# Transformer block: layer norms, ReLU attention, cosine/sine-weighted magnitude feed-forward

A Trainium2 kernel in raw Bass, and a series of changes to it. Each change is traced through the code, then its result is given.

The kernel normalises 2048 rows of x in four chunks, transposes them and projects K, Q and V, splitting K and Q into high and low float32r parts that DMAs replicate into `k_rep` and `q_rep`. Attention then runs four query chunks of 64 steps each: the tensor engine writes scores into three rotating PSUM pairs `sc`, scalar and vector each apply ReLU to half the heads into a four-slot `w_buf`, and the tensor engine multiplies by `v_sb` into `pv[0]` or `pv[1]`. Output projection, two further layer norms and the cosine/sine feed-forward of a finished chunk run as hooks inside the next pass, or after the last one, with gpsimd doing residual additions and sync storing results. Before and during the first pass the same eight PSUM banks also hold transposes and projections. Every cross-engine dependency is carried by an explicit semaphore count, and same-engine dependencies that need it are awaited too, for example through `Own`.

## The inputs

The reference program's inputs, by name, type and shape:

~~~text
L0_attn_x: float32 [1, 2048, 128]
L0_attn_w_qkv: float32 [128, 384]
L0_attn_w_out: float32 [128, 128]
L0_attn_b_out: float32 [128]
L0_attn_gamma: float32 [128]
L0_attn_beta: float32 [128]
L0_ffn_theta: float32 [128, 128]
L0_ffn_phi: float32 [128, 128]
L0_ffn_theta_noise: float32 [128, 128]
L0_ffn_phi_noise: float32 [128, 128]
~~~

## The kernel

This version passes the check below.

~~~python
import math
from contextlib import ExitStack
import concourse.bass as bass
from concourse import mybir
F32 = mybir.dt.float32
F32R = mybir.dt.float32r
ALU = mybir.AluOpType
ACT = mybir.ActivationFunctionType
P = 128
S, D, H = 2048, 128, 16
HD = D // H
NT = S // P
TPC = 4
NC = NT // TPC
CW = TPC * P
G = 4
HPG = H // G
VW = 32
STEPS = G * NT
W_STEPS = 4
WARM_UP = 12
PSUM_PAIRS = 3
LN_EPS = 1e-5
DEN_EPS = 1e-6 * math.sqrt(HD)
TWO_PI = 2 * math.pi
ROUND = 1.5 * 2.0**23
TWO_PI_PARTS = (6.28125, 0.0019340515136718750, TWO_PI - 6.28125 - 0.0019340515136718750)
PI_BELOW = 3.1415925
NORM_SEQ = 2
POST_SEQ = 6
class Own:
    def __init__(self, engine, sem, base=0):
        self.engine, self.sem, self.base, self.n = engine, sem, base, 0
    def __call__(self, instruction):
        self.n += 1
        instruction.then_inc(self.sem, 1)
        self.engine.wait_ge(self.sem, self.base + self.n)
def block_kernel(nc, x, w_qkv, w_out, b_out, gamma, beta, theta, phi, theta_noise, phi_noise, out):
    x_v = x.rearrange("o (p t) d -> p (o t) d", p=P)
    out_v = out.rearrange("o (p t) d -> p (o t) d", p=P)
    ctx = ExitStack()
    with ctx:
        def sb(name, shape, dt=F32):
            return ctx.enter_context(nc.sbuf_tensor(name, shape, dt))
        def sem(name):
            return ctx.enter_context(nc.semaphore(name))
        ident = sb("ident", [P, P])
        x_sb = sb("x_sb", [P, NT, D])
        xn = sb("xn", [P, NT, D])
        x_beta = sb("x_beta", [P, NT, D])
        xT = sb("xT", [P, NT * P])
        wqkv_sb = sb("wqkv_sb", [P, 3 * D])
        w3 = sb("w3", [P, 3, D])
        wout_sb = sb("wout_sb", [P, D])
        bout_b = sb("bout_b", [P, D])
        gamma_b = sb("gamma_b", [P, D])
        beta_b = sb("beta_b", [P, D])
        k_hi = sb("k_hi", [P, S], F32R)
        k_lo = sb("k_lo", [P, S], F32R)
        q_hi = sb("q_hi", [P, S], F32R)
        q_lo = sb("q_lo", [P, S], F32R)
        k_rep = sb("k_rep", [P, G, S], F32R)
        q_rep = sb("q_rep", [P, G, CW], F32R)
        v_sb = sb("v_sb", [P, NT, H, VW])
        w_buf = sb("w_buf", [P, W_STEPS, HPG, CW])
        pv_sb = sb("pv_sb", [P, CW])
        den = sb("den", [P, TPC, HPG])
        o_sb = sb("o_sb", [P, TPC, D])
        oT = sb("oT", [P, CW])
        y = sb("y", [P, TPC, D])
        z = sb("z", [P, TPC, D])
        x1 = sb("x1", [P, TPC, D])
        x1n = sb("x1n", [P, TPC, D])
        x1T = sb("x1T", [P, CW])
        sq = sb("sq", [P, 2, CW])
        x2 = sb("x2", [P, TPC, D])
        angles = sb("angles", [P, 4, D])
        turns = sb("turns", [P, 2, D])
        ffn_w = sb("ffn_w", [P, 2, D])
        stats = sb("stats", [P, NT, 6])
        mv = sb("mv", [P, NT, 2])
        inv_var = sb("inv_var", [P, NT])
        rstd = sb("rstd", [P, NT])
        stats_p = sb("stats_p", [P, TPC, 6])
        mv_p = sb("mv_p", [P, TPC, 2])
        iv_p = sb("iv_p", [P, TPC])
        spare = sb("spare", [P, 1])
        spare_act = sb("spare_act", [P, 1])
        rs_p = sb("rs_p", [P, TPC])
        sc = [ctx.enter_context(nc.psum_tensor(f"sc{i}", [P, 2, CW], F32)) for i in range(PSUM_PAIRS)]
        pv = [ctx.enter_context(nc.psum_tensor(f"pv{i}", [P, CW], F32)) for i in range(2)]
        xT_bank = [sc[0][:, 0, :], sc[0][:, 1, :], pv[1][:, :], pv[1][:, :]]
        k_bank = [sc[1][:, 0, :], sc[1][:, 1, :], pv[1][:, :], pv[1][:, :]]
        v_bank = [sc[2][:, 0, :], pv[0][:, :], pv[1][:, :], pv[1][:, :]]
        q_bank = [pv[0][:, :], pv[0][:, :], pv[1][:, :], pv[0][:, :]]
        x_loaded = [sem(f"x_loaded{c}") for c in range(NC)]
        wqkv_loaded = sem("wqkv_loaded")
        consts_loaded = sem("consts_loaded")
        angles_loaded = sem("angles_loaded")
        ident_zero = sem("ident_zero")
        ident_ready = sem("ident_ready")
        w3_ready = sem("w3_ready")
        v_pad = sem("v_pad")
        ln_own = sem("ln_own")
        var_ready = sem("var_ready")
        rstd_ready = sem("rstd_ready")
        xn_ready = sem("xn_ready")
        xT_done = sem("xT_done")
        xT_ready = sem("xT_ready")
        k_done = sem("k_done")
        q_done = sem("q_done")
        v_done = sem("v_done")
        k_hi_ready = sem("k_hi_ready")
        k_lo_ready = sem("k_lo_ready")
        q_hi_ready = sem("q_hi_ready")
        q_lo_ready = sem("q_lo_ready")
        v_ready = sem("v_ready")
        k0_loaded = [sem(f"k0_loaded{c}") for c in range(NC)]
        k_loaded = [None] + [sem(f"k_loaded{g}") for g in range(1, G)]
        q_first = sem("q_first")
        q_loaded = [sem(f"q_loaded{g}") for g in range(G)]
        xb_ready = sem("xb_ready")
        trig_own = sem("trig_own")
        angles_ready = sem("angles_ready")
        ffn_w_ready = sem("ffn_w_ready")
        scores = [sem("scores_act"), sem("scores_dve")]
        relu = [sem("relu_act"), sem("relu_dve")]
        pv_done = sem("pv_done")
        pv_out = sem("pv_out")
        pvT_done = sem("pvT_done")
        norm_own = sem("norm_own")
        normed = sem("normed")
        oT_done = sem("oT_done")
        oT_ready = sem("oT_ready")
        proj_done = sem("proj_done")
        post_own = sem("post_own")
        y_ready = sem("y_ready")
        iv_ready = sem("iv_ready")
        rs_ready = sem("rs_ready")
        z_ready = sem("z_ready")
        z_own = sem("z_own")
        x1_ready = sem("x1_ready")
        x1n_ready = sem("x1n_ready")
        x1T_done = sem("x1T_done")
        x1T_ready = sem("x1T_ready")
        real_done = sem("real_done")
        imag_done = sem("imag_done")
        sq_ready = sem("sq_ready")
        sum_ready = sem("sum_ready")
        abs_ready = sem("abs_ready")
        x2_ready = sem("x2_ready")
        stored = sem("stored")
        def chunk(c):
            return bass.ds(c * TPC, TPC)
        def row(v, d):
            return v[:, :].unsqueeze(1).to_broadcast([P, d, D])
        with nc.Block() as block:
            @block.sync
            def _(sp):
                def replicate_q(c, g):
                    for j in range(4):
                        src = q_lo if j % 2 else q_hi
                        sp.dma_start(
                            q_rep[j:P:4, g, :].bitcast(F32),
                            src[32 * g:32 * g + 32, bass.ds(c * CW, CW)].bitcast(F32),
                        ).then_inc(q_loaded[g], 16)
                def replicate_k(g, lo, n, done, parts=range(4)):
                    for j in parts:
                        src = k_lo if j // 2 else k_hi
                        sp.dma_start(
                            k_rep[j:P:4, g, lo:lo + n].bitcast(F32),
                            src[32 * g:32 * g + 32, lo:lo + n].bitcast(F32),
                        ).then_inc(done, 16)
                def store(c):
                    sp.wait_ge(x2_ready, c + 1)
                    sp.dma_start(out_v[:, chunk(c), :], x2[:, :, :]).then_inc(stored, 16)
                def next_queries(c, g):
                    if isinstance(c, int):
                        sp.wait_ge(q_lo_ready, c + 2)
                    for s in scores:
                        sp.wait_ge(s, STEPS * c + NT * (g + 1))
                    replicate_q(c + 1, g)
                sp.dma_start(x_sb[:, 0:TPC, :], x_v[:, 0:TPC, :]).then_inc(x_loaded[0], 16)
                sp.dma_start(wqkv_sb[:, :], w_qkv).then_inc(wqkv_loaded, 16)
                for c in range(1, NC):
                    sp.dma_start(x_sb[:, chunk(c), :], x_v[:, chunk(c), :]).then_inc(x_loaded[c], 16)
                for dst, src in ((bout_b, b_out), (gamma_b, gamma), (beta_b, beta)):
                    sp.dma_start(dst[:, :], src.partition_broadcast(P)).then_inc(consts_loaded, 16)
                sp.dma_start(wout_sb[:, :], w_out).then_inc(consts_loaded, 16)
                for n, src in enumerate((theta, phi, theta_noise, phi_noise)):
                    sp.dma_start(angles[:, n, :], src).then_inc(angles_loaded, 16)
                for c in range(NC):
                    sp.wait_ge(k_hi_ready, c + 1)
                    replicate_k(0, c * CW, CW, k0_loaded[c], (0, 1))
                    sp.wait_ge(k_lo_ready, c + 1)
                    replicate_k(0, c * CW, CW, k0_loaded[c], (2, 3))
                    if c == 0:
                        sp.wait_ge(q_lo_ready, 1)
                        for j in (1, 3):
                            sp.dma_start(q_rep[j:P:4, 0, :].bitcast(F32),
                                         q_lo[0:32, 0:CW].bitcast(F32)).then_inc(q_loaded[0], 16)
                for g in range(1, G):
                    replicate_q(0, g)
                    replicate_k(g, 0, S, k_loaded[g])
                for g in range(G):
                    next_queries(0, g)
                with sp.Fori(1, NC - 1) as c:
                    next_queries(c, 0)
                    next_queries(c, 1)
                    store(c - 1)
                    next_queries(c, 2)
                    next_queries(c, 3)
                store(NC - 2)
                store(NC - 1)
                sp.wait_ge(stored, 16 * NC)
            @block.gpsimd
            def _(pool):
                nc.gpsimd.memset(ident[:, :], 0.0).then_inc(ident_zero, 1)
                pool.wait_ge(ident_zero, 1)
                nc.gpsimd.affine_select(out=ident[:, :], in_=ident[:, :], compare_op=ALU.not_equal, fill=1.0,
                                        base=0, pattern=[[-1, P]], channel_multiplier=1).then_inc(ident_ready, 1)
                pool.wait_ge(wqkv_loaded, 16)
                for n in range(3):
                    src = wqkv_sb[:, :].rearrange("p (h c d) -> p c h d", h=H, c=3)[:, n]
                    nc.gpsimd.tensor_copy(w3[:, n, :].rearrange("p (h d) -> p h d", h=H), src).then_inc(w3_ready, 1)
                for g in range(G):
                    heads = slice(HPG * g, HPG * (g + 1))
                    nc.gpsimd.memset(v_sb[:, :, heads, HD + 1:VW], 0.0).then_inc(v_pad, 1)
                    nc.gpsimd.memset(v_sb[:, :, heads, HD:HD + 1], 1.0).then_inc(v_pad, 1)
                    if g == 0:
                        pool.wait_ge(q_hi_ready, 1)
                        for j in (0, 2):
                            pool.dma_start(q_rep[j:P:4, 0, :].bitcast(F32),
                                           q_hi[0:32, 0:CW].bitcast(F32)).then_inc(q_first, 16)
                pool.wait_ge(consts_loaded, 64)
                pool.wait_ge(xn_ready, NC)
                pool.wait_ge(xT_done, NC)
                for c in range(NC):
                    nc.gpsimd.tensor_tensor(xn[:, chunk(c), :], xn[:, chunk(c), :], row(bout_b, TPC),
                                            ALU.add).then_inc(xb_ready, 1)
                    nc.gpsimd.tensor_tensor(x_beta[:, chunk(c), :], x_sb[:, chunk(c), :], row(beta_b, TPC),
                                            ALU.add).then_inc(xb_ready, 1)
                def post(c):
                    pool.wait_ge(z_ready, c + 1)
                    if not isinstance(c, int) or c > 0:
                        pool.wait_ge(x2_ready, c)
                    nc.gpsimd.tensor_tensor(y[:, :, :], z[:, :, :], row(gamma_b, TPC), ALU.mult).then_inc(z_own, 1)
                    pool.wait_ge(z_own, c + 1)
                    nc.gpsimd.tensor_tensor(x1[:, :, :], y[:, :, :], x_beta[:, chunk(c), :],
                                            ALU.add).then_inc(x1_ready, 1)
                    pool.wait_ge(sq_ready, 2 * c + 2)
                    nc.gpsimd.tensor_tensor(sq[:, 0, :], sq[:, 0, :], sq[:, 1, :], ALU.add).then_inc(sum_ready, 1)
                    pool.wait_ge(abs_ready, c + 1)
                    if not isinstance(c, int) or c > 0:
                        pool.wait_ge(stored, 16 * c)
                    nc.gpsimd.tensor_tensor(x2[:, :, :].rearrange("p t d -> p (t d)"), sq[:, 1, :],
                                            x1[:, :, :].rearrange("p t d -> p (t d)"),
                                            ALU.add).then_inc(x2_ready, 1)
                pool.wait_ge(xb_ready, 2 * NC)
                post(0)
                with pool.Fori(1, NC) as c:
                    post(c)
            @block.scalar
            def _(act):
                def root(c):
                    act.wait_ge(var_ready, c + 1)
                    nc.scalar.activation(rstd[:, chunk(c)], inv_var[:, chunk(c)], ACT.Sqrt).then_inc(rstd_ready, 1)
                def take_xT(c):
                    act.wait_ge(xT_done, c + 1)
                    nc.scalar.copy(xT[:, c * CW:(c + 1) * CW], xT_bank[c]).then_inc(xT_ready, 1)
                def take_k(c):
                    act.wait_ge(k_done, c + 1)
                    nc.scalar.copy(k_hi[:, c * CW:(c + 1) * CW], k_bank[c]).then_inc(k_hi_ready, 1)
                def take_q(c):
                    act.wait_ge(q_done, c + 1)
                    nc.scalar.copy(q_hi[:, c * CW:(c + 1) * CW], q_bank[c]).then_inc(q_hi_ready, 1)
                def take_v(c):
                    act.wait_ge(v_done, c + 1)
                    nc.scalar.copy(v_sb[:, chunk(c), :, 0:HD],
                                   v_bank[c].rearrange("p (t h d) -> p t h d", t=TPC, h=H)).then_inc(v_ready, 1)
                root(0)
                root(1)
                take_xT(0)
                take_k(0)
                take_q(0)
                root(2)
                take_xT(1)
                take_v(0)
                take_k(1)
                root(3)
                take_xT(2)
                def relu_step(c, s):
                    act.wait_ge(scores[0], STEPS * c + s + 1)
                    nc.scalar.activation(w_buf[:, s % W_STEPS, 0:2, :], sc[2 * s % PSUM_PAIRS][:, :, :],
                                         ACT.Relu).then_inc(relu[0], 1)
                def take_pv(m):
                    act.wait_ge(pv_done, m + 1)
                    if not isinstance(m, int) or m > 0:
                        act.wait_ge(pvT_done, m)
                    nc.scalar.copy(pv_sb[:, :], pv[1 if take_pv.odd else 0][:, :]).then_inc(pv_out, 1)
                def trig():
                    act.wait_ge(angles_ready, 1)
                    nc.scalar.activation(ffn_w[:, :, :], angles[:, 0:2, :], ACT.Sin).then_inc(ffn_w_ready, 1)
                def sqrt_table():
                    nc.scalar.activation(spare_act[:, :], rstd[:, 0:1], ACT.Sqrt)
                def take_oT(j):
                    act.wait_ge(oT_done, j + 1)
                    nc.scalar.copy(oT[:, :], pv[1][:, :]).then_inc(oT_ready, 1)
                def post_root(j, n):
                    act.wait_ge(iv_ready, 2 * j + n + 1)
                    nc.scalar.activation(rs_p[:, :], iv_p[:, :], ACT.Sqrt).then_inc(rs_ready, 1)
                def take_x1T(j):
                    act.wait_ge(x1T_done, j + 1)
                    nc.scalar.copy(x1T[:, :], pv[0][:, :]).then_inc(x1T_ready, 1)
                def square(j, n):
                    act.wait_ge((real_done, imag_done)[n], j + 1)
                    if n == 0 and (not isinstance(j, int) or j > 0):
                        act.wait_ge(x2_ready, j)
                    nc.scalar.activation(sq[:, n, :], pv[0][:, :], ACT.Square).then_inc(sq_ready, 1)
                def magnitude(j):
                    act.wait_ge(sum_ready, j + 1)
                    nc.scalar.activation(sq[:, 1, :], sq[:, 0, :], ACT.Sqrt).then_inc(abs_ready, 1)
                def after_pass(j):
                    return [((0, 6), lambda: take_oT(j)), ((0, 11), lambda: post_root(j, 0)),
                            ((1, 3), lambda: post_root(j, 1)), ((1, 8), lambda: take_x1T(j)),
                            ((1, 10), lambda: square(j, 0)), ((1, 12), lambda: square(j, 1)),
                            ((1, 14), lambda: magnitude(j))]
                def run_pass(c, hooks):
                    for g in range(G):
                        for k in range(NT):
                            relu_step(c, NT * g + k)
                            if k == 1 and not (isinstance(c, int) and c == 0 and g == 0):
                                take_pv.odd = g % 2 == 0
                                take_pv(G * c + g - 1)
                            for at, hook in hooks:
                                if at == (g, k):
                                    hook()
                run_pass(0, [((0, 0), lambda: take_v(1)), ((0, 1), lambda: take_xT(3)), ((0, 3), lambda: take_k(2)), ((0, 5), lambda: take_k(3)),
                             ((0, 7), lambda: take_v(2)), ((0, 9), lambda: take_v(3)),
                             ((1, 8), lambda: take_q(1)), ((2, 8), lambda: take_q(2)),
                             ((3, 8), lambda: take_q(3)), ((2, 12), trig), ((3, 3), sqrt_table)])
                with act.Fori(1, NC) as c:
                    run_pass(c, after_pass(c - 1))
                take_pv.odd = True
                take_pv(G * NC - 1)
                for _, hook in after_pass(NC - 1):
                    hook()
            @block.vector
            def _(dve):
                own = Own(dve, ln_own)
                def statistics(c):
                    dve.wait_ge(x_loaded[c], 16)
                    for t in range(c * TPC, (c + 1) * TPC):
                        last = nc.vector.bn_stats(stats[:, t, :], x_sb[:, t, :])
                    own(last)
                    for t in range(c * TPC, (c + 1) * TPC):
                        last = nc.vector.bn_aggr(mv[:, t, :], stats[:, t, :])
                    own(last)
                    own(nc.vector.tensor_scalar_add(inv_var[:, chunk(c)], mv[:, chunk(c), 1], LN_EPS))
                    nc.vector.reciprocal(inv_var[:, chunk(c)], inv_var[:, chunk(c)]).then_inc(var_ready, 1)
                def normalise_x(c):
                    dve.wait_ge(rstd_ready, c + 1)
                    for t in range(c * TPC, (c + 1) * TPC):
                        last = nc.vector.tensor_scalar(xn[:, t, :], x_sb[:, t, :], mv[:, t, 0:1], rstd[:, t:t + 1],
                                                       ALU.subtract, ALU.mult)
                    last.then_inc(xn_ready, 1)
                def low_part(lo, hi, hi_ready, lo_ready, c, bank):
                    cols = slice(c * CW, (c + 1) * CW)
                    dve.wait_ge(hi_ready, c + 1)
                    nc.vector.tensor_tensor(lo[:, cols], bank, hi[:, cols].bitcast(F32),
                                            ALU.subtract).then_inc(lo_ready, 1)
                def take_k(c):
                    low_part(k_lo, k_hi, k_hi_ready, k_lo_ready, c, k_bank[c])
                def take_q(c):
                    low_part(q_lo, q_hi, q_hi_ready, q_lo_ready, c, q_bank[c])
                statistics(0)
                normalise_x(0)
                statistics(1)
                normalise_x(1)
                statistics(2)
                take_k(0)
                take_q(0)
                normalise_x(2)
                take_k(1)
                statistics(3)
                normalise_x(3)
                def relu_step(c, s):
                    dve.wait_ge(scores[1], STEPS * c + s + 1)
                    nc.vector.tensor_scalar(w_buf[:, s % W_STEPS, 2:4, :], sc[(2 * s + 1) % PSUM_PAIRS][:, :, :],
                                            0.0, None, ALU.max).then_inc(relu[1], 1)
                def normalise(m, bank, g):
                    own = Own(dve, norm_own, NORM_SEQ * m)
                    pvT = bank[:, :].rearrange("p (t i v) -> p t i v", t=TPC, i=HPG)
                    dve.wait_ge(pvT_done, m + 1)
                    own(nc.vector.tensor_scalar_add(den[:, :, :], pvT[:, :, :, HD], DEN_EPS))
                    own(nc.vector.reciprocal(den[:, :, :], den[:, :, :]))
                    if g == 0 and not (isinstance(m, int) and m == 0):
                        dve.wait_ge(oT_done, m // G if isinstance(m, int) else normalise.chunk)
                    nc.vector.tensor_tensor(
                        o_sb[:, :, 32 * g:32 * g + 32].rearrange("p t (i d) -> p t i d", i=HPG),
                        pvT[:, :, :, 0:HD], den[:, :, :].unsqueeze(3).to_broadcast([P, TPC, HPG, HD]),
                        ALU.mult).then_inc(normed, 1)
                def trig_angles(own):
                    both = angles[:, 0:2, :]
                    def add_noise():
                        dve.wait_ge(angles_loaded, 64)
                        own(nc.vector.tensor_tensor(both, both, angles[:, 2:4, :], ALU.add))
                    def in_turns():
                        nc.vector.tensor_scalar(turns[:, 0, :], angles[:, 0, :], 1 / TWO_PI, 0.25, ALU.mult, ALU.add)
                        own(nc.vector.tensor_scalar(turns[:, 1, :], angles[:, 1, :], 1 / TWO_PI, None, ALU.mult))
                    def whole_turns():
                        own(nc.vector.tensor_scalar_add(turns[:, :, :], turns[:, :, :], ROUND))
                        own(nc.vector.tensor_scalar_add(turns[:, :, :], turns[:, :, :], -ROUND))
                    def subtract(part):
                        own(nc.vector.scalar_tensor_tensor(out=both, in0=turns[:, :, :], scalar=-part, in1=both,
                                                           op0=ALU.mult, op1=ALU.add))
                    def clamp():
                        own(nc.vector.tensor_scalar_add(angles[:, 0, :], angles[:, 0, :], math.pi / 2))
                        nc.vector.tensor_scalar(both, both, PI_BELOW, -PI_BELOW, ALU.min,
                                                ALU.max).then_inc(angles_ready, 1)
                    return [add_noise, in_turns, whole_turns,
                            *(lambda part=part: subtract(part) for part in TWO_PI_PARTS), clamp]
                class Post:
                    def __init__(self, j):
                        self.j = j
                        self.own = Own(dve, post_own, POST_SEQ * j)
                    def residual(self):
                        dve.wait_ge(proj_done, self.j + 1)
                        nc_y = nc.vector.tensor_tensor(y[:, :, :], pv[1][:, :].rearrange("p (t d) -> p t d", t=TPC),
                                                       xn[:, chunk(self.j), :], ALU.add)
                        nc_y.then_inc(y_ready, 1)
                        dve.wait_ge(y_ready, self.j + 1)
                    def stats(self, src):
                        for t in range(TPC):
                            last = nc.vector.bn_stats(stats_p[:, t, :], src[:, t, :])
                        self.own(last)
                    def second_stats(self):
                        dve.wait_ge(x1_ready, self.j + 1)
                        self.stats(x1)
                    def inverse(self):
                        nc.vector.memset(spare[:, :], 0.0)
                        for t in range(TPC):
                            last = nc.vector.bn_aggr(mv_p[:, t, :], stats_p[:, t, :])
                        self.own(last)
                        self.own(nc.vector.tensor_scalar_add(iv_p[:, :], mv_p[:, :, 1], LN_EPS))
                        nc.vector.reciprocal(iv_p[:, :], iv_p[:, :]).then_inc(iv_ready, 1)
                    def scale(self, dst, src, n, done, part):
                        if part == 0:
                            dve.wait_ge(rs_ready, 2 * self.j + n + 1)
                        for t in (2 * part, 2 * part + 1):
                            last = nc.vector.tensor_scalar(dst[:, t, :], src[:, t, :], mv_p[:, t, 0:1],
                                                           rs_p[:, t:t + 1], ALU.subtract, ALU.mult)
                        if part == 1:
                            last.then_inc(done, 1)
                def after_pass(j):
                    post = Post(j)
                    return [((0, 8), post.residual), ((0, 9), lambda: post.stats(y)), ((0, 10), post.inverse),
                            ((0, 12), lambda: post.scale(z, y, 0, z_ready, 0)),
                            ((0, 13), lambda: post.scale(z, y, 0, z_ready, 1)),
                            ((1, 1), post.second_stats), ((1, 2), post.inverse),
                            ((1, 5), lambda: post.scale(x1n, x1, 1, x1n_ready, 0)),
                            ((1, 6), lambda: post.scale(x1n, x1, 1, x1n_ready, 1))]
                def run_pass(c, hooks):
                    for g in range(G):
                        for k in range(NT):
                            relu_step(c, NT * g + k)
                            if k == 3 and not (isinstance(c, int) and c == 0 and g == 0):
                                normalise.chunk = c
                                normalise(G * c + g - 1, pv[(g + 1) % 2], (g - 1) % G)
                            for at, hook in hooks:
                                if at == (g, k):
                                    hook()
                own = Own(dve, trig_own)
                run_pass(0, [((0, 3), lambda: take_k(2)), ((0, 5), lambda: take_k(3)),
                             ((1, 8), lambda: take_q(1)), ((2, 8), lambda: take_q(2)),
                             ((3, 8), lambda: take_q(3))]
                         + [((1 + n // 8, 9 + n % 8 if n < 7 else n - 7), part)
                            for n, part in enumerate(trig_angles(own))])
                dve.wait_ge(xb_ready, 2 * NC)
                with dve.Fori(1, NC) as c:
                    run_pass(c, after_pass(c - 1))
                normalise(G * NC - 1, pv[1], G - 1)
                for _, hook in after_pass(NC - 1):
                    hook()
            @block.tensor
            def _(pe):
                def transpose_x(c):
                    pe.wait_ge(xn_ready, c + 1)
                    if c == 3:
                        pe.wait_ge(xT_ready, 3)
                    for t in range(TPC):
                        last = nc.tensor.transpose(xT_bank[c][:, t * P:(t + 1) * P], xn[:, c * TPC + t, :],
                                                   ident[:, :])
                    last.then_inc(xT_done, 1)
                def project_k(c):
                    if c == 2:
                        pe.wait_ge(xT_ready, 4)
                    elif c == 3:
                        pe.wait_ge(k_hi_ready, 3)
                        pe.wait_ge(k_lo_ready, 3)
                    else:
                        pe.wait_ge(xT_ready, c + 1)
                    nc.tensor.matmul(k_bank[c], w3[:, 1, :], xT[:, c * CW:(c + 1) * CW], start=True,
                                     stop=True).then_inc(k_done, 1)
                def project_q(c):
                    if c > 0:
                        pe.wait_ge(normed, c)
                    nc.tensor.matmul(q_bank[c], w3[:, 0, :], xT[:, c * CW:(c + 1) * CW], start=True,
                                     stop=True).then_inc(q_done, 1)
                def project_v(c):
                    if c == 2:
                        pe.wait_ge(k_hi_ready, 4)
                        pe.wait_ge(k_lo_ready, 4)
                    elif c == 3:
                        pe.wait_ge(v_ready, 3)
                    for t in range(TPC):
                        last = nc.tensor.matmul(v_bank[c][:, t * P:(t + 1) * P],
                                                xT[:, (c * TPC + t) * P:(c * TPC + t + 1) * P], w3[:, 2, :],
                                                start=True, stop=True)
                    last.then_inc(v_done, 1)
                def warm_up(n):
                    for _ in range(n):
                        nc.tensor.matmul(pv[0][:, 0:P], ident[:, :], ident[:, :], start=True, stop=True)
                pe.wait_ge(ident_ready, 1)
                warm_up(WARM_UP)
                transpose_x(0)
                pe.wait_ge(w3_ready, 3)
                project_k(0)
                project_q(0)
                transpose_x(1)
                project_k(1)
                project_v(0)
                transpose_x(2)
                pe.wait_ge(q_lo_ready, 1)
                warm_up(WARM_UP // 2)
                def score_step(c, s):
                    g, k = divmod(s, NT)
                    first = isinstance(c, int) and c == 0
                    if k == 0:
                        if first and g == 0:
                            pe.wait_ge(q_first, 32)
                            pe.wait_ge(q_loaded[0], 32)
                        else:
                            pe.wait_ge(q_loaded[g], 64 * (c + 1) - (32 if g == 0 else 0))
                    if first and g == 0 and k % TPC == 0:
                        pe.wait_ge(k0_loaded[k // TPC], 64)
                    if first and g > 0 and k == 0:
                        pe.wait_ge(k_loaded[g], 64)
                    for half in range(2):
                        pair = 2 * s + half
                        buf = pair % PSUM_PAIRS
                        if pair >= PSUM_PAIRS:
                            user, back = pair - PSUM_PAIRS, 0
                        else:
                            user, back = next(p for p in range(2 * STEPS - 1, 0, -1) if p % PSUM_PAIRS == buf), 1
                        if not (first and back):
                            pe.wait_ge(relu[user % 2], STEPS * (c - back) + user // 2 + 1)
                        elif buf == 0:
                            pe.wait_ge(xT_ready, 2)
                        elif buf == 1:
                            pe.wait_ge(k_hi_ready, 2)
                            pe.wait_ge(k_lo_ready, 2)
                        else:
                            pe.wait_ge(v_ready, 1)
                        for i in (2 * half, 2 * half + 1):
                            rows = slice(32 * i, 32 * i + 32)
                            last = nc.tensor.matmul(sc[buf][:, i % 2, :], k_rep[rows, g, k * P:(k + 1) * P],
                                                    q_rep[rows, g, :], start=True, stop=True)
                        last.then_inc(scores[half], 1)
                def value_step(c, s):
                    g, k = divmod(s, NT)
                    first = isinstance(c, int) and c == 0
                    bank = pv[g % 2]
                    if k == 0:
                        if first:
                            pe.wait_ge(v_pad, 2 * (g + 1))
                        if not first or g >= 2:
                            pe.wait_ge(normed, G * c + g - 1)
                        if first and g == 1:
                            pe.wait_ge(v_ready, NC)
                        if first and g >= 2:
                            pe.wait_ge(q_lo_ready, g)
                        if not first and g == 0:
                            pe.wait_ge(q_lo_ready, NC)
                        if not first and g == 1:
                            pe.wait_ge(y_ready, c)
                        if not first and g == 2:
                            pe.wait_ge(sq_ready, 2 * c)
                    if first and g == 0 and k % TPC == 0:
                        pe.wait_ge(v_ready, max(2, k // TPC + 1))
                    for i in range(HPG):
                        if i % 2 == 0:
                            pe.wait_ge(relu[i // 2], STEPS * c + s + 1)
                        last = nc.tensor.matmul(bank[32 * i:32 * i + 32, :], v_sb[:, k, HPG * g + i, :],
                                                w_buf[:, s % W_STEPS, i, :], start=(k == 0), stop=(k == NT - 1))
                    if k == NT - 1:
                        last.then_inc(pv_done, 1)
                def transpose_tiles(bank, src, done):
                    for t in range(TPC):
                        last = nc.tensor.transpose(bank[:, t * P:(t + 1) * P], src(t), ident[:, :])
                    last.then_inc(done, 1)
                def transpose_pv(m, bank):
                    pe.wait_ge(pv_out, m + 1)
                    transpose_tiles(bank, lambda t: pv_sb[:, t * P:(t + 1) * P], pvT_done)
                def transpose_o(j):
                    pe.wait_ge(normed, G * j + G)
                    transpose_tiles(pv[1], lambda t: o_sb[:, t, :], oT_done)
                def project_out(j):
                    pe.wait_ge(oT_ready, j + 1)
                    for t in range(TPC):
                        last = nc.tensor.matmul(pv[1][:, t * P:(t + 1) * P], oT[:, t * P:(t + 1) * P], wout_sb[:, :],
                                                start=True, stop=True)
                    last.then_inc(proj_done, 1)
                def transpose_x1(j, last_chunk=False):
                    pe.wait_ge(x1n_ready, j + 1)
                    pe.wait_ge(normed, G * j + G + (0 if last_chunk else 1))
                    transpose_tiles(pv[0], lambda t: x1n[:, t, :], x1T_done)
                def ffn(j, n, done):
                    if n == 0:
                        pe.wait_ge(x1T_ready, j + 1)
                    else:
                        pe.wait_ge(sq_ready, 2 * j + 1)
                    for t in range(TPC):
                        last = nc.tensor.matmul(pv[0][:, t * P:(t + 1) * P], x1T[:, t * P:(t + 1) * P],
                                                ffn_w[:, n, :], start=True, stop=True)
                    last.then_inc(done, 1)
                def after_pass(j, last_chunk=False):
                    return [((0, 5), lambda: transpose_o(j)), ((0, 7), lambda: project_out(j)),
                            ((1, 7), lambda: transpose_x1(j, last_chunk)), ((1, 9), lambda: ffn(j, 0, real_done)),
                            ((1, 11), lambda: ffn(j, 1, imag_done))]
                def run_pass(c, hooks):
                    for s in range(STEPS):
                        score_step(c, s)
                        if s == 0:
                            if isinstance(c, int) and c == 0:
                                project_v(1)
                            else:
                                value_step(c - 1, STEPS - 1)
                            continue
                        g, k = divmod(s - 1, NT)
                        if k == 2 and not (isinstance(c, int) and c == 0 and g == 0):
                            transpose_pv(G * c + g - 1, pv[(g + 1) % 2])
                        for at, hook in hooks:
                            if at == (g, k):
                                hook()
                        value_step(c, s - 1)
                run_pass(0, [((0, 0), lambda: transpose_x(3)), ((0, 2), lambda: project_k(2)),
                             ((0, 4), lambda: project_k(3)), ((0, 6), lambda: project_v(2)),
                             ((0, 8), lambda: project_v(3))]
                         + [((c, 7), lambda c=c: project_q(c)) for c in range(1, NC)])
                pe.wait_ge(consts_loaded, 64)
                pe.wait_ge(ffn_w_ready, 1)
                with pe.Fori(1, NC) as c:
                    run_pass(c, after_pass(c - 1))
                value_step(NC - 1, STEPS - 1)
                transpose_pv(G * NC - 1, pv[1])
                for _, hook in after_pass(NC - 1, True):
                    hook()
_INS = ["x", "w_qkv", "w_out", "b_out", "gamma", "beta", "theta", "phi", "theta_noise", "phi_noise"]
def kernel(**inputs):
    import numpy as np
    import concourse.bacc as bacc
    from concourse.bass_utils import run_bass_kernel_spmd
    nc = bacc.Bacc("TRN2", target_bir_lowering=False, num_devices=1)
    arrays, args = {}, []
    for name in _INS:
        full = ("L0_attn_" if name in _INS[:6] else "L0_ffn_") + name
        a = np.ascontiguousarray(inputs[full])
        arrays[f"{name}_dram"] = a
        args.append(nc.dram_tensor(f"{name}_dram", a.shape, mybir.dt.from_np(a.dtype), kind="ExternalInput").ap())
    args.append(nc.dram_tensor("out_dram", (1, S, D), F32, kind="ExternalOutput").ap())
    block_kernel(nc, *args)
    r = run_bass_kernel_spmd(nc, [arrays], core_ids=[0])
    return r.results[0]["out_dram"]
~~~

## The check

Each version is built for the chip and then run in the instruction-level simulator with its race detector on. The run must end, and the outputs must be finite and agree with the reference within bounds. A version can fail by a data race (a PSUM bank conflict among them), a semaphore race, a deadlock, NaN or inf, wrong values, a read of memory that it has not written, or a refusal by the build. The simulator fills memory that was never written with NaN and refuses most reads of bytes that still belong to an earlier tile.

## Change 1, to the kernel above

~~~diff
--- before.py
+++ after.py
@@ -91,7 +91,7 @@
         pv = [ctx.enter_context(nc.psum_tensor(f"pv{i}", [P, CW], F32)) for i in range(2)]
         xT_bank = [sc[0][:, 0, :], sc[0][:, 1, :], pv[1][:, :], pv[1][:, :]]
         k_bank = [sc[1][:, 0, :], sc[1][:, 1, :], pv[1][:, :], pv[1][:, :]]
-        v_bank = [sc[2][:, 0, :], pv[0][:, :], pv[1][:, :], pv[1][:, :]]
+        v_bank = [sc[2][:, 0, :], sc[2][:, 1, :], pv[1][:, :], pv[1][:, :]]
         q_bank = [pv[0][:, :], pv[0][:, :], pv[1][:, :], pv[0][:, :]]
         x_loaded = [sem(f"x_loaded{c}") for c in range(NC)]
         wqkv_loaded = sem("wqkv_loaded")
@@ -288,6 +288,7 @@
                 take_v(0)
                 take_k(1)
                 root(3)
+                take_v(1)
                 take_xT(2)
                 def relu_step(c, s):
                     act.wait_ge(scores[0], STEPS * c + s + 1)
@@ -335,7 +336,7 @@
                             for at, hook in hooks:
                                 if at == (g, k):
                                     hook()
-                run_pass(0, [((0, 0), lambda: take_v(1)), ((0, 1), lambda: take_xT(3)), ((0, 3), lambda: take_k(2)), ((0, 5), lambda: take_k(3)),
+                run_pass(0, [((0, 1), lambda: take_xT(3)), ((0, 3), lambda: take_k(2)), ((0, 5), lambda: take_k(3)),
                              ((0, 7), lambda: take_v(2)), ((0, 9), lambda: take_v(3)),
                              ((1, 8), lambda: take_q(1)), ((2, 8), lambda: take_q(2)),
                              ((3, 8), lambda: take_q(3)), ((2, 12), trig), ((3, 3), sqrt_table)])
@@ -518,21 +519,15 @@
                                                 xT[:, (c * TPC + t) * P:(c * TPC + t + 1) * P], w3[:, 2, :],
                                                 start=True, stop=True)
                     last.then_inc(v_done, 1)
-                def warm_up(n):
-                    for _ in range(n):
-                        nc.tensor.matmul(pv[0][:, 0:P], ident[:, :], ident[:, :], start=True, stop=True)
-                pe.wait_ge(ident_ready, 1)
-                warm_up(WARM_UP)
                 transpose_x(0)
                 pe.wait_ge(w3_ready, 3)
                 project_k(0)
                 project_q(0)
+                project_v(0)
                 transpose_x(1)
                 project_k(1)
-                project_v(0)
+                project_v(1)
                 transpose_x(2)
-                pe.wait_ge(q_lo_ready, 1)
-                warm_up(WARM_UP // 2)
                 def score_step(c, s):
                     g, k = divmod(s, NT)
                     first = isinstance(c, int) and c == 0
@@ -561,7 +556,7 @@
                             pe.wait_ge(k_hi_ready, 2)
                             pe.wait_ge(k_lo_ready, 2)
                         else:
-                            pe.wait_ge(v_ready, 1)
+                            pe.wait_ge(v_ready, 2)
                         for i in (2 * half, 2 * half + 1):
                             rows = slice(32 * i, 32 * i + 32)
                             last = nc.tensor.matmul(sc[buf][:, i % 2, :], k_rep[rows, g, k * P:(k + 1) * P],
@@ -576,6 +571,9 @@
                             pe.wait_ge(v_pad, 2 * (g + 1))
                         if not first or g >= 2:
                             pe.wait_ge(normed, G * c + g - 1)
+                        if first and g == 0:
+                            pe.wait_ge(q_hi_ready, 1)
+                            pe.wait_ge(q_lo_ready, 1)
                         if first and g == 1:
                             pe.wait_ge(v_ready, NC)
                         if first and g >= 2:
@@ -587,7 +585,7 @@
                         if not first and g == 2:
                             pe.wait_ge(sq_ready, 2 * c)
                     if first and g == 0 and k % TPC == 0:
-                        pe.wait_ge(v_ready, max(2, k // TPC + 1))
+                        pe.wait_ge(v_ready, k // TPC + 1)
                     for i in range(HPG):
                         if i % 2 == 0:
                             pe.wait_ge(relu[i // 2], STEPS * c + s + 1)
@@ -632,9 +630,7 @@
                     for s in range(STEPS):
                         score_step(c, s)
                         if s == 0:
-                            if isinstance(c, int) and c == 0:
-                                project_v(1)
-                            else:
+                            if not (isinstance(c, int) and c == 0):
                                 value_step(c - 1, STEPS - 1)
                             continue
                         g, k = divmod(s - 1, NT)
~~~

The change moves V chunk 1 into `sc[2][:, 1, :]`, runs `project_v(0)`, `project_v(1)` and `take_v(1)` earlier, adjusts the related waits and removes `warm_up` with the lines around it. Two things are to be checked: whether every read of `ident` by `transpose_x` is ordered after the writes of `ident`, and whether `sc[2]` is overwritten by `score_step` only after both V chunks are copied out.

On gpsimd, `ident` is written by a `memset` and then by `affine_select`, whose completion raises `ident_ready` to 1. The diff deletes `pe.wait_ge(ident_ready, 1)`, so the tensor engine's stream opens with `transpose_x(0)`. The wait there is `pe.wait_ge(xn_ready, c + 1)`, a count of 1. It is raised by `normalise_x(0)` on vector, behind `rstd_ready` 1 from scalar, `var_ready` 1 from vector and `x_loaded[0]` 16 from the sync queue's load. Every link of that chain lies outside gpsimd. The first gpsimd count the tensor engine awaits is `w3_ready` 3, and that line stands after `transpose_x(0)`. The read of `ident` is therefore unordered with the `affine_select` write.

Scores first enter `sc[2]` as pair 2, in `score_step(0, 1)`, behind `pe.wait_ge(v_ready, 2)`. Scalar runs `take_v(0)` and then `take_v(1)`, each adding 1, so a count of 2 means both halves were copied out. This place holds.

The first transpose can thus multiply `xn` by an unfinished identity.

Verdict: it fails with a data race.

Result: the version failed with a data race.

~~~text
RaceCondition: Single-core race (core 0)
READ(ident) without proper synchronization with prior op WRITE(ident) which is Pool instruction #7, but this READ is only synchronized with Pool instructions through #4.
Prior Instruction I-238 :  PL TensorScalarAffineSelect out=[dt.float32@ident_set:[[128, 128], [1, 128]]] in=[R[Pool_val_1065353216_239], dt.float32@ident_set:[[128, 128], [1, 128]]] base=0 pattern=[[-1, 128]] channel_multiplier=1 compare_op=AluOpType.not_equal fill_value=nan  update:S[ident_ready]++1
Current Instruction I-1525 :  PE Matmult wait:S[xn_ready]>=1 out=[dt.float32@sc0_set:[[1024, 128], [1, 128]]] in=[dt.float32@ident_set:[[128, 128], [1, 128]], dt.float32@xn_set:[[2048, 128], [1, 128]]] start_tensor_calc=True stop_tensor_calc=True is_transpose=True tile_size=(128, 128) tile_position=(0, 0) 
~~~

## Change 2, to the kernel above

~~~diff
--- before.py
+++ after.py
@@ -91,7 +91,7 @@
         pv = [ctx.enter_context(nc.psum_tensor(f"pv{i}", [P, CW], F32)) for i in range(2)]
         xT_bank = [sc[0][:, 0, :], sc[0][:, 1, :], pv[1][:, :], pv[1][:, :]]
         k_bank = [sc[1][:, 0, :], sc[1][:, 1, :], pv[1][:, :], pv[1][:, :]]
-        v_bank = [sc[2][:, 0, :], pv[0][:, :], pv[1][:, :], pv[1][:, :]]
+        v_bank = [sc[2][:, 0, :], sc[2][:, 1, :], pv[1][:, :], pv[1][:, :]]
         q_bank = [pv[0][:, :], pv[0][:, :], pv[1][:, :], pv[0][:, :]]
         x_loaded = [sem(f"x_loaded{c}") for c in range(NC)]
         wqkv_loaded = sem("wqkv_loaded")
@@ -229,9 +229,12 @@
                     nc.gpsimd.memset(v_sb[:, :, heads, HD:HD + 1], 1.0).then_inc(v_pad, 1)
                     if g == 0:
                         pool.wait_ge(q_hi_ready, 1)
-                        for j in (0, 2):
-                            pool.dma_start(q_rep[j:P:4, 0, :].bitcast(F32),
-                                           q_hi[0:32, 0:CW].bitcast(F32)).then_inc(q_first, 16)
+                        pool.wait_ge(q_lo_ready, 1)
+                        for j in range(4):
+                            pool.dma_start(
+                                q_rep[j:P:4, 0, :].bitcast(F32),
+                                (q_lo if j % 2 else q_hi)[0:32, 0:CW].bitcast(F32),
+                            ).then_inc(q_first, 16)
                 pool.wait_ge(consts_loaded, 64)
                 pool.wait_ge(xn_ready, NC)
                 pool.wait_ge(xT_done, NC)
@@ -288,10 +291,11 @@
                 take_v(0)
                 take_k(1)
                 root(3)
+                take_v(1)
                 take_xT(2)
                 def relu_step(c, s):
                     act.wait_ge(scores[0], STEPS * c + s + 1)
-                    nc.scalar.activation(w_buf[:, s % W_STEPS, 0:2, :], sc[2 * s % PSUM_PAIRS][:, :, :],
+                    nc.scalar.activation(w_buf[:, s % 3, 0:2, :], sc[2 * s % PSUM_PAIRS][:, :, :],
                                          ACT.Relu).then_inc(relu[0], 1)
                 def take_pv(m):
                     act.wait_ge(pv_done, m + 1)
@@ -335,7 +339,7 @@
                             for at, hook in hooks:
                                 if at == (g, k):
                                     hook()
-                run_pass(0, [((0, 0), lambda: take_v(1)), ((0, 1), lambda: take_xT(3)), ((0, 3), lambda: take_k(2)), ((0, 5), lambda: take_k(3)),
+                run_pass(0, [((0, 1), lambda: take_xT(3)), ((0, 3), lambda: take_k(2)), ((0, 5), lambda: take_k(3)),
                              ((0, 7), lambda: take_v(2)), ((0, 9), lambda: take_v(3)),
                              ((1, 8), lambda: take_q(1)), ((2, 8), lambda: take_q(2)),
                              ((3, 8), lambda: take_q(3)), ((2, 12), trig), ((3, 3), sqrt_table)])
@@ -527,9 +531,10 @@
                 pe.wait_ge(w3_ready, 3)
                 project_k(0)
                 project_q(0)
+                project_v(0)
                 transpose_x(1)
                 project_k(1)
-                project_v(0)
+                project_v(1)
                 transpose_x(2)
                 pe.wait_ge(q_lo_ready, 1)
                 warm_up(WARM_UP // 2)
@@ -561,7 +566,7 @@
                             pe.wait_ge(k_hi_ready, 2)
                             pe.wait_ge(k_lo_ready, 2)
                         else:
-                            pe.wait_ge(v_ready, 1)
+                            pe.wait_ge(v_ready, 2)
                         for i in (2 * half, 2 * half + 1):
                             rows = slice(32 * i, 32 * i + 32)
                             last = nc.tensor.matmul(sc[buf][:, i % 2, :], k_rep[rows, g, k * P:(k + 1) * P],
@@ -576,6 +581,9 @@
                             pe.wait_ge(v_pad, 2 * (g + 1))
                         if not first or g >= 2:
                             pe.wait_ge(normed, G * c + g - 1)
+                        if first and g == 0:
+                            pe.wait_ge(q_hi_ready, 1)
+                            pe.wait_ge(q_lo_ready, 1)
                         if first and g == 1:
                             pe.wait_ge(v_ready, NC)
                         if first and g >= 2:
@@ -587,7 +595,7 @@
                         if not first and g == 2:
                             pe.wait_ge(sq_ready, 2 * c)
                     if first and g == 0 and k % TPC == 0:
-                        pe.wait_ge(v_ready, max(2, k // TPC + 1))
+                        pe.wait_ge(v_ready, k // TPC + 1)
                     for i in range(HPG):
                         if i % 2 == 0:
                             pe.wait_ge(relu[i // 2], STEPS * c + s + 1)
@@ -632,9 +640,7 @@
                     for s in range(STEPS):
                         score_step(c, s)
                         if s == 0:
-                            if isinstance(c, int) and c == 0:
-                                project_v(1)
-                            else:
+                            if not (isinstance(c, int) and c == 0):
                                 value_step(c - 1, STEPS - 1)
                             continue
                         g, k = divmod(s - 1, NT)
~~~

The change moves V chunk 1 to `sc[2][:, 1, :]` and its work earlier, issues four query copies from gpsimd, and indexes the scalar engine's `w_buf` writes by `s % 3`. Two things are to be checked: whether `value_step` reads the `w_buf` slot that both `relu_step` functions filled, and whether the `q_first` and `q_loaded[0]` waits cover every write of `q_rep[:, 0, :]` before `score_step` reads it.

`value_step` reads `w_buf[:, s % W_STEPS, i, :]` with `W_STEPS` 4, and vector fills heads 2:4 of that slot. Scalar now fills heads 0:2 of slot `s % 3`. The slots agree for s = 0, 1, 2; at s = 3 scalar writes slot 0 while the tensor engine reads heads 0:2 of slot 3, still unwritten. This is a fault, met at `value_step(0, 3)`.

For `q_rep[j:P:4, 0, :]`, gpsimd issues j = 0, 1, 2, 3 and adds 64 to `q_first`. Sync still issues j = 1 and 3 into the same rows, adding 32 to `q_loaded[0]`. Both queues await `q_lo_ready` 1, and neither awaits the other, so each of those row sets has two unordered DMA writes. `score_step(0, 0)` also awaits `q_first` 32 of 64, which names no particular copies.

`q_loaded[0]` 32 comes from the sync copies and gates the first scores, so this clash precedes the `w_buf` fault. Both writers carry the same `q_lo` bytes, so the double write alone would not harm a chip; the short `q_first` count could.

Verdict: it fails with a data race.

Result: the version failed with a data race.

~~~text
RaceCondition: Single-core race (core 0)
WRITE(q_rep) without proper synchronization with prior op WRITE(q_rep) that updates q_first to 32, but this WRITE only waited on q_first >= 0. Both are SDMA packets (numbered per (queue, engine) ring, over the whole run, in the order their producers registered them): prior is packets on SWDGE queue 0 (qPoolDynamic) engines 0,1,2,3,4,5,6,7,8,9,10,11,12,13,14,15 (#1 on engine 0); current is packets on HWDGE queue of SP (qSPDynamicHW) engines 0,1,2,3,4,5,6,7,8,9,10,11,12,13,14,15 (#17 on engine 0): different DMA queues, and nothing but a waited semaphore orders packets across queues. Remedy: wait [cut]
[cut]
~~~

## Change 3, to the kernel above

~~~diff
--- before.py
+++ after.py
@@ -91,7 +91,7 @@
         pv = [ctx.enter_context(nc.psum_tensor(f"pv{i}", [P, CW], F32)) for i in range(2)]
         xT_bank = [sc[0][:, 0, :], sc[0][:, 1, :], pv[1][:, :], pv[1][:, :]]
         k_bank = [sc[1][:, 0, :], sc[1][:, 1, :], pv[1][:, :], pv[1][:, :]]
-        v_bank = [sc[2][:, 0, :], pv[0][:, :], pv[1][:, :], pv[1][:, :]]
+        v_bank = [sc[2][:, 0, :], sc[2][:, 1, :], pv[1][:, :], pv[1][:, :]]
         q_bank = [pv[0][:, :], pv[0][:, :], pv[1][:, :], pv[0][:, :]]
         x_loaded = [sem(f"x_loaded{c}") for c in range(NC)]
         wqkv_loaded = sem("wqkv_loaded")
@@ -288,6 +288,7 @@
                 take_v(0)
                 take_k(1)
                 root(3)
+                take_v(1)
                 take_xT(2)
                 def relu_step(c, s):
                     act.wait_ge(scores[0], STEPS * c + s + 1)
@@ -335,7 +336,7 @@
                             for at, hook in hooks:
                                 if at == (g, k):
                                     hook()
-                run_pass(0, [((0, 0), lambda: take_v(1)), ((0, 1), lambda: take_xT(3)), ((0, 3), lambda: take_k(2)), ((0, 5), lambda: take_k(3)),
+                run_pass(0, [((0, 1), lambda: take_xT(3)), ((0, 3), lambda: take_k(2)), ((0, 5), lambda: take_k(3)),
                              ((0, 7), lambda: take_v(2)), ((0, 9), lambda: take_v(3)),
                              ((1, 8), lambda: take_q(1)), ((2, 8), lambda: take_q(2)),
                              ((3, 8), lambda: take_q(3)), ((2, 12), trig), ((3, 3), sqrt_table)])
@@ -527,9 +528,10 @@
                 pe.wait_ge(w3_ready, 3)
                 project_k(0)
                 project_q(0)
+                project_v(0)
                 transpose_x(1)
                 project_k(1)
-                project_v(0)
+                project_v(1)
                 transpose_x(2)
                 pe.wait_ge(q_lo_ready, 1)
                 warm_up(WARM_UP // 2)
@@ -561,7 +563,7 @@
                             pe.wait_ge(k_hi_ready, 2)
                             pe.wait_ge(k_lo_ready, 2)
                         else:
-                            pe.wait_ge(v_ready, 1)
+                            pe.wait_ge(v_ready, 2)
                         for i in (2 * half, 2 * half + 1):
                             rows = slice(32 * i, 32 * i + 32)
                             last = nc.tensor.matmul(sc[buf][:, i % 2, :], k_rep[rows, g, k * P:(k + 1) * P],
@@ -576,6 +578,9 @@
                             pe.wait_ge(v_pad, 2 * (g + 1))
                         if not first or g >= 2:
                             pe.wait_ge(normed, G * c + g - 1)
+                        if first and g == 0:
+                            pe.wait_ge(q_hi_ready, 1)
+                            pe.wait_ge(q_lo_ready, 1)
                         if first and g == 1:
                             pe.wait_ge(v_ready, NC)
                         if first and g >= 2:
@@ -587,7 +592,7 @@
                         if not first and g == 2:
                             pe.wait_ge(sq_ready, 2 * c)
                     if first and g == 0 and k % TPC == 0:
-                        pe.wait_ge(v_ready, max(2, k // TPC + 1))
+                        pe.wait_ge(v_ready, k // TPC + 1)
                     for i in range(HPG):
                         if i % 2 == 0:
                             pe.wait_ge(relu[i // 2], STEPS * c + s + 1)
@@ -632,9 +637,7 @@
                     for s in range(STEPS):
                         score_step(c, s)
                         if s == 0:
-                            if isinstance(c, int) and c == 0:
-                                project_v(1)
-                            else:
+                            if not (isinstance(c, int) and c == 0):
                                 value_step(c - 1, STEPS - 1)
                             continue
                         g, k = divmod(s - 1, NT)
~~~

The change moves V chunk 1 into `sc[2][:, 1, :]`, runs `project_v(0)`, `project_v(1)` and `take_v(1)` earlier, and adjusts the waits of `score_step` and `value_step`. Two things are to be checked: whether `score_step` first writes `sc[2]` only after both V chunks are copied out, and whether the new order of `project_v` and `take_v` leaves no circular wait between the tensor and scalar engines.

`sc[2]` is first a score buffer for pair 2, the first half of `score_step(0, 1)`. That pair takes the branch `pe.wait_ge(v_ready, 2)`. Scalar runs `take_v(0)` and then `take_v(1)`, each adding 1 on completion, so 2 is reached when both halves of `sc[2]` have been copied out. Each half is 512 float32, one 2 KiB bank, so `project_v(1)` can write the second half while `take_v(0)` reads the first. The overwrite is ordered. The lowered count in `value_step` is safe too: V chunk 1 no longer uses `pv[0]`, whose earlier readers, the two `take_q(0)`, are covered by `q_hi_ready` 1 and `q_lo_ready` 1.

For the circle, the tensor engine reaches `project_v(1)` after awaiting `ident_ready` 1, `xn_ready` 2, `w3_ready` 3 and `xT_ready` 2. Scalar supplies `xT_ready` 2 in `take_xT(1)`, ahead of both `take_v` calls. `v_done` 1 is raised before `transpose_x(1)` and `v_done` 2 after `project_k(1)`. Between them scalar needs `k_done` 2, and `var_ready` 4 for `root(3)`; vector's path to that count needs `k_hi_ready` 2 from `take_k(1)`, which precedes `root(3)`. Scalar thus reaches `v_ready` 2 before its first `relu_step`, and no score is needed. Both places hold.

Verdict: it passes the check.

Result: the version passed the check.
